# A change to a kernel

A Trainium2 kernel in raw Bass. Each change is traced through the code before it is run; then its result is given, and at the end why.

## The inputs

From the reference program:

~~~python
kernel_name = 'mk_conv_attn_hybrid_d4_conv_nchw256_r2_aa7cbd'
~~~

The reference program's inputs, by name, type and shape:

~~~text
x: float32 [4, 128, 32, 32]
L0_conv_gn_gamma: float32 [128]
L0_conv_gn_beta: float32 [128]
L0_conv_qkv_w: float32 [384, 128]
L0_conv_qkv_b: float32 [384]
L0_conv_proj_w: float32 [128, 128]
L0_conv_proj_b: float32 [128]
L1_conv_w_out: float32 [128, 128]
L1_conv_b_out: float32 [128]
L2_attn_w_qkv: float32 [128, 768]
L2_attn_w_out: float32 [256, 128]
L2_attn_b_out: float32 [128]
L2_ffn_Wr: float32 [128, 8]
L2_ffn_br: float32 [8]
L2_ffn_W1: float32 [8, 128, 128]
L2_ffn_b1: float32 [8, 128]
L2_ffn_g1: float32 [8, 128]
L2_ffn_be1: float32 [8, 128]
L2_ffn_m1: float32 [8, 128]
L2_ffn_v1: float32 [8, 128]
L2_ffn_W2: float32 [8, 128, 128]
L2_ffn_b2: float32 [8, 128]
L2_ffn_g2: float32 [8, 128]
L2_ffn_be2: float32 [8, 128]
L2_ffn_m2: float32 [8, 128]
L2_ffn_v2: float32 [8, 128]
L2_ffn_Wo: float32 [8, 128, 128]
L2_ffn_bo: float32 [8, 128]
L3_attn_g_in_w: float32 [384, 128]
L3_attn_g_in_b: float32 [384]
L3_attn_g_out_w: float32 [128, 128]
L3_attn_g_out_b: float32 [128]
L3_attn_t_in_w: float32 [384, 128]
L3_attn_t_in_b: float32 [384]
L3_attn_t_out_w: float32 [128, 128]
L3_attn_t_out_b: float32 [128]
L3_attn_fus_w1: float32 [256, 256]
L3_attn_fus_b1: float32 [256]
L3_attn_fus_w2: float32 [128, 256]
L3_attn_fus_b2: float32 [128]
L3_attn_ffn_w1: float32 [256, 128]
L3_attn_ffn_b1: float32 [256]
L3_attn_ffn_w2: float32 [128, 256]
L3_attn_ffn_b2: float32 [128]
L3_attn_gn_g: float32 [128]
L3_attn_gn_b: float32 [128]
L3_attn_fn_g: float32 [128]
L3_attn_fn_b: float32 [128]
L3_ffn_W_gat: float32 [128, 16]
L3_ffn_att_src: float32 [4, 4]
L3_ffn_att_dst: float32 [4, 4]
L3_ffn_b_gat: float32 [16]
L3_ffn_ln_gamma: float32 [16]
L3_ffn_ln_beta: float32 [16]
L3_ffn_W1: float32 [4, 128, 256]
L3_ffn_b1: float32 [4, 256]
L3_ffn_W2: float32 [4, 256, 128]
L3_ffn_b2: float32 [4, 128]
L3_ffn_edge_index: int32 [2, 524288]
~~~

## The kernel

This version passes the check below. Parts that the changes do not touch are left out, as marked.

~~~python
import itertools
from contextlib import ExitStack, contextmanager
import concourse.bass as bass
from concourse import mybir
F32 = mybir.dt.float32
BF16 = mybir.dt.bfloat16
I32 = mybir.dt.int32
ALU = mybir.AluOpType
ACT = mybir.ActivationFunctionType
AX = mybir.AxisListType
P = 128
B, IMG = 4, 32
# ... lines 13 to 15 left out
MT = M // P
BANK = 512
NC2 = N // BANK
ROW = 32
E1, E2 = 8, 4
GH, GE = 4, 4
# ... lines 22 to 27 left out
def stage(nc, *names, pool_dma=False):
    with ExitStack() as c:
        sems = [c.enter_context(nc.semaphore(f"{n}_{next(SERIAL)}")) for n in names]
# ... lines 31 to 49 left out
def sbuf(nc, name, shape, dt):
    return nc.sbuf_tensor(f"{name}_{next(SERIAL)}", shape, dt)
# ... lines 52 to 55 left out
    def link(instruction):
        count[0] += 1
        instruction.then_inc(done, 1)
        engine.wait_ge(done, count[0])
# ... lines 60 to 68 left out
    def link(self, instruction):
        self.add(instruction)
        self.wait()
# ... lines 72 to 78 left out
        self.psum, self.ready, self.off = psum, ready, off
# ... lines 80 to 102 left out
def affine(nc, on_act, out, in_, scale=1.0, bias=0.0, func=ACT.Identity):
    if on_act:
        return nc.scalar.activation(out, in_, func, bias=bias, scale=scale)
    return nc.vector.tensor_scalar(out, in_, scale, bias, ALU.mult, ALU.add)
def product_pass(nc, ps, n, product, evacuate, by="ad"):
    ring = ps.shape[1]
    with stage(nc, "product_ready", "off_by_act", "off_by_dve") as (block, ready, by_act, by_dve):
        done = {"a": by_act, "d": by_dve}
        share = {e: [i for i in range(n) if by[i % len(by)] == e] for e in "ad"}
        @block.tensor
        def _(pe):
            for i in range(n):
                if i >= ring:
                    e = by[(i - ring) % len(by)]
                    pe.wait_ge(done[e], share[e].index(i - ring) + 1)
# ... lines 118 to 145 left out
        link(nc.gpsimd.affine_select(out=out, in_=out, compare_op=compare, fill=fill, base=base,
                                     pattern=pattern, channel_multiplier=1))
# ... lines 148 to 156 left out
        link(nc.gpsimd.affine_select(out=view, in_=view, compare_op=ALU.is_ge, fill=0.0,
                                     base=size - 1, pattern=high, channel_multiplier=-1))
# ... lines 159 to 187 left out
C_GN_G, C_GN_B, C_QKV_B, C_PROJ_B, C_L1_B = 0, 1, 2, 5, 6
C_MOE = 7
C_G_IN = C_MOE + 80
C_G_OUT, C_T_IN, C_T_OUT, C_FUS1, C_FFN1, C_B1 = C_G_IN + 3, C_G_IN + 4, C_G_IN + 7, C_G_IN + 8, C_G_IN + 10, C_G_IN + 12
C_N3_G, C_N3_B = C_B1 + 2 * E2, C_B1 + 2 * E2 + 1
def begin(nc, k, w, parts, pad):
    with ExitStack() as c:
# ... lines 195 to 200 left out
        opened = Opening(nc, k, c, 0, parts, h[:], qk[:])
        rows = [(C_GN_G, w["L0_conv_gn_gamma"]), (C_GN_B, w["L0_conv_gn_beta"]), (C_QKV_B, w["L0_conv_qkv_b"]),
                (C_PROJ_B, w["L0_conv_proj_b"]), (C_L1_B, w["L1_conv_b_out"])]
# ... lines 204 to 234 left out
                     for i, name in enumerate(("L3_ffn_att_src", "L3_ffn_att_dst"))]
        images = [(k.x_cm[:, b], w["x"][b].rearrange("c h w -> c (h w)")) for b in range(B)]
        straight += images[1:]
        PRESSING = 2
        n_loads = len(straight) + len(sources) - PRESSING
        tiles = [raw[:, i, :] for i in range(sum(n_tiles))]
        groups = [(tiles[i:i + 4], k.turned[:, i:min(i + 4, len(tiles)), :]) for i in range(0, len(tiles), 4)]
        order = [0, None] + list(range(1, len(groups)))
        (block, cleared, image_in, pressing_in, rows_in, loaded, made, listed, turned, off, v_cleared, chained, scaled,
         *opening_signals) = c.enter_context(stage(
             nc, "cleared", "image_in", "pressing_in", "rows_in", "loaded", "made", "listed", "turned", "off", "v_cleared",
             "chained", "scaled", *Opening.SIGNALS))
        opened.signals(*opening_signals)
        def bank_of(i):
            return ps[:, i % 6]
        @block.gpsimd
        def _(pool):
            nc.gpsimd.memset(table[:], 0.0).then_inc(cleared, 1)
            link = linker(pool, made)
            make_constants(nc, k, link, True)
            nc.gpsimd.memset(k.v_ext[:], 1.0).then_inc(v_cleared, 1)
            nc.gpsimd.memset(pad[:], 0.0).then_inc(v_cleared, 1)
            pool.wait_ge(v_cleared, 2)
            nc.gpsimd.memset(k.stacks[STACK:STACK + 3, 1, 0:3], 1.0).then_inc(v_cleared, 1)
            pool.wait_ge(v_cleared, 3)
            nc.gpsimd.iota(whole[:, 0:1], [[0, 1]], base=0, channel_multiplier=OWNED).then_inc(listed, 1)
            nc.gpsimd.iota(k.tiles[:], [[1, MT]], base=1, channel_multiplier=0,
                           allow_small_or_imprecise_dtypes=True).then_inc(listed, 1)
            make_constants(nc, k, link, False)
        @block.sync
        def _(sp):
            sp.dma_start(*images[0]).then_inc(image_in, 16)
            for out, in_ in straight:
                sp.dma_start(out, in_).then_inc(loaded, 16)
            opened.store(sp)
            start_stacks(sp, k, 32, 0)
            sp.wait_ge(loaded, 16 * n_loads)
        @block.tensor
        def _(pe):
            def turn(i):
                j = order[i]
                if i >= 6:
                    pe.wait_ge(off, i - 5)
                for t, tile in enumerate([table[:]] if j is None else groups[j][0]):
                    last = nc.tensor.transpose(bank_of(i)[:, t * P:(t + 1) * P], tile, k.ident[:])
                last.then_inc(turned, 1)
            pe.wait_ge(made, FIRST_CONSTANTS)
            pe.wait_ge(pressing_in, 16 * PRESSING)
            turn(0)
            pe.wait_ge(rows_in, 16 * len(rows))
            turn(1)
            opened.average(pe)
            for i in range(6):
                opened.product(pe, i)
            pe.wait_ge(loaded, 16 * n_loads)
            for i in range(2, len(order)):
                turn(i)
        def carry_turned(i):
            j = order[i]
            out = k.cols[:].unsqueeze(1) if j is None else groups[j][1]
            return out, bank_of(i)[:, 0:out.shape[1] * P].rearrange("p (k n) -> p k n", n=P)
        @block.scalar
        def _(act):
            def load(i):
                first, source = sum(n_tiles[:i]), sources[i]
                return act.dma_start(raw[:, first:first + n_tiles[i], :].rearrange(
                    "p (r q) n -> p r q n", q=source.shape[1] // P), source.rearrange("(r p) (q n) -> p r q n", p=P, n=P))
            for i in range(PRESSING):
                load(i).then_inc(pressing_in, 16)
            act.wait_ge(cleared, 1)
            for r, a in rows:
                v = as_rows(a)
                act.dma_start(table[r:r + v.shape[0], :], v).then_inc(rows_in, 16)
            for i in range(PRESSING, len(sources)):
                load(i).then_inc(loaded, 16)
            act.wait_ge(made, FIRST_CONSTANTS)
            opened.root(act)
            act.wait_ge(off, 2)
            for j in range(2):
                v = C_MOE + E1 * (4 + 5 * j)
                nc.scalar.activation(k.bn[:, j, 0, :], k.cols[:, v:v + E1], ACT.Sqrt,
                                     bias=k.eps[:, 1:2]).then_inc(scaled, 1)
            for j in range(2):
                for i in range(2):
                    opened.carry_off(act, 2 * j + i)
                opened.round(act, j, 0)
            act.wait_ge(v_cleared, 1)
            opened.carry_off(act, 4)
            opened.round(act, 0, 1)
            opened.round(act, 1, 1)
            opened.carry_off(act, 5)
            start_stacks(act, k, 32, 1)
        @block.vector
        def _(dve):
            link = linker(dve, chained)
            def carry_off(i):
                dve.wait_ge(turned, i + 1)
                nc.vector.tensor_copy(*carry_turned(i)).then_inc(off, 1)
            nc.vector.memset(k.stacks[STACK:STACK + 3, 1, 3:8], 1.0)
            carry_off(0)
            carry_off(1)
            dve.wait_ge(off, 2)
            link(nc.vector.tensor_scalar(k.qb[:, 0:1], k.cols[:, C_QKV_B:C_QKV_B + 1], 32 ** -0.5, None, ALU.mult))
            dve.wait_ge(image_in, 16)
            opened.normalise(dve, link)
            opened.subtract(dve, nc.vector)
            for i in range(2, len(order)):
                carry_off(i)
            dve.wait_ge(off, len(order))
            dve.wait_ge(loaded, 16 * n_loads)
# ... lines 345 to 348 left out
            link(nc.vector.tensor_scalar(k.qb[:, 1:2], k.cols[:, C_G_IN:C_G_IN + 1], 16 ** -0.5, None, ALU.mult))
            link(nc.vector.tensor_scalar(k.qb[:, 4:8], k.cols[:, C_FUS1:C_FUS1 + 4], 0.5, None, ALU.mult))
            link(nc.vector.tensor_tensor(k.wide[:, 1], k.wide[:, 1], k.wide[:, 5], ALU.add))
            link(nc.vector.tensor_scalar(k.qb[:, 3:4], k.cols[:, C_T_IN:C_T_IN + 1], 32 ** -0.5, None, ALU.mult))
# ... lines 353 to 356 left out
            dve.wait_ge(scaled, 2)
            for j in range(2):
                b_, g_, be_, m_ = (k.cols[:, C_MOE + E1 * (i + 5 * j):C_MOE + E1 * (i + 5 * j + 1)] for i in range(4))
                link(nc.vector.reciprocal(k.bn[:, j, 0, :], k.bn[:, j, 0, :]))
                link(nc.vector.tensor_tensor(k.bn[:, j, 0, :], k.bn[:, j, 0, :], g_, ALU.mult))
                link(nc.vector.tensor_tensor(k.bn[:, j, 1, :], b_, m_, ALU.subtract))
                link(nc.vector.tensor_tensor(k.bn[:, j, 1, :], k.bn[:, j, 1, :], k.bn[:, j, 0, :], ALU.mult))
                link(nc.vector.tensor_tensor(k.bn[:, j, 1, :], k.bn[:, j, 1, :], be_, ALU.add))
            make_bounds(nc, k, dve, link, whole, listed)
def group_norm(nc, k, x, out, mean_matrix, gamma, beta):
    with ExitStack() as c:
        stats = c.enter_context(sbuf(nc, "gn_stats", [P, NC2, 6], F32))
        s = c.enter_context(sbuf(nc, "gn_s", [P, 8], F32))
        ps = c.enter_context(psum(nc, "gn_ps", [P, BANK], F32))
        block, chained, ready, averaged, rooted = c.enter_context(stage(nc, "chained", "moments", "averaged", "rooted"))
        @block.vector
        def _(dve):
            link = linker(dve, chained)
# ... lines 375 to 383 left out
            link(nc.vector.reciprocal(s[:, 6:7], s[:, 6:7]))
# ... lines 385 to 398 left out
        def _(act):
            act.wait_ge(ready, 2)
            nc.scalar.activation(s[:, 6:7], s[:, 5:6], ACT.Sqrt, bias=k.eps[:, 0:1]).then_inc(rooted, 1)
def layer_norm(nc, k, x, out, gamma=None, beta=None, ps=None, turned=None):
    with ExitStack() as c:
        stats = c.enter_context(sbuf(nc, "ln_stats", [P, NT, 6], F32))
        s = c.enter_context(sbuf(nc, "ln_s", [P, NT, 2], F32))
        block, chained, collected, ready, rooted, normed, half_ready, turned_ready, off = c.enter_context(stage(
            nc, "chained", "collected", "variance", "rooted", "normed", "half_ready", "turned_ready", "off"))
        HALF = NT // 2
        @block.vector
        def _(dve):
# ... lines 411 to 418 left out
            for t in range(NT):
                nc.vector.tensor_scalar(out[:, t, :], x[:, t, :], s[:, t, 0:1], s[:, t, 1:2], ALU.subtract,
                                        ALU.mult).then_inc(normed, 1)
            if gamma is not None:
                for u in range(2):
                    dve.wait_ge(normed, HALF * (u + 1))
# ... lines 425 to 432 left out
        def _(act):
            act.wait_ge(ready, NT)
            nc.scalar.activation(s[:, :, 1], s[:, :, 1], ACT.Sqrt, bias=k.eps[:, 0:1]).then_inc(rooted, 1)
# ... lines 436 to 438 left out
        if turned is not None:
            @block.tensor
            def _(pe):
                for u in range(2):
                    if gamma is not None:
                        pe.wait_ge(half_ready, u + 1)
                    for t in range(HALF):
                        if gamma is None:
                            pe.wait_ge(normed, HALF * u + t + 1)
# ... lines 448 to 452 left out
WIDTH = {16: 32, 32: 64}
VISIT = {16: 2, 32: 2}
# ... lines 455 to 463 left out
def dense_attention(nc, k, hd, o_cm, bias, w_out, finish, beside=None):
    heads = P // hd
    per = len(STACKS[hd])
    share = 32 // hd
    groups = heads // share
    width, visit = WIDTH[hd], VISIT[hd]
    lag = visit + 1 if visit > 1 else 1
    steps = [(g * share + j, m) for g in range(groups) for m in range(NT) for j in range(share)]
    in_group = share * NT
    probs_ring = visit + 2
# ... lines 474 to 484 left out
    for h in range(share):
        schedule_rows("first", h)
    for s in range(len(steps)):
        r = s + in_group + AHEAD
        schedule(s, tiles(in_group if s == 0 else r, r + 1))
        if (s + 1) % NT == 0 and s + in_group < len(steps):
            schedule_rows(s, (s + in_group) // NT)
    order = {"s": {}, "r": {}}
    for i, item in enumerate(items):
        order[item[0]][i] = len(order[item[0]])
    RING = 3
    with ExitStack() as c:
        ring = c.enter_context(psum(nc, "att_ring", [P, RING, BANK], F32))
        ST = c.enter_context(psum(nc, "att_ST", [P, 2, N], F32))
        O = c.enter_context(psum(nc, "att_O", [P, BANK], F32))
        probs = c.enter_context(sbuf(nc, "att_probs", [P, probs_ring, N], F32))
        if share > 1:
            raw = c.enter_context(sbuf(nc, "att_raw", [P, 2, BANK], F32))
        half_max = c.enter_context(sbuf(nc, "att_half_max", [P, 2, NT, NC2], F32))
# ... lines 504 to 509 stand in the diff
             nc, "ring_ready", "reduced", "rows_off", "chained", "parts_ready", "st_ready", "probs_ready",
             "mixed_ready", "off_by_act", "off_by_dve", "moved_even", "moved_odd", "normed", "biased", "projected",
             "finished", "edges_loaded", "edges_linked", "edges_coded", "edges_chained",
             "edges_folded", "edges_stored"))
        moved = (moved_even, moved_odd)
        OFF_BY_ACT = NC2 if share == 1 else 1
        MOVES = 2 * share * NC2
        ends = {g: (g + 1) * in_group - 1 for g in range(groups)}
        def rows_of_group(x, g, n):
            return x[32 * g:32 * g + 32, n * BANK:(n + 1) * BANK]
        @block.tensor
        def _(pe):
            def bank_free(i):
                if i >= RING:
                    kind = items[i - RING][0]
                    pe.wait_ge(reduced if kind == "s" else rows_off, order[kind][i - RING] + 1)
# ... lines 526 to 541 left out
            def scores_transposed(s):
                h, m = steps[s]
# ... lines 544 to 555 left out
            def mix(v):
                pe.wait_ge(probs_ready, (v + 1) * visit)
                g = v * visit // in_group
                if v * visit % in_group == 0 and g >= 1:
                    pe.wait_ge(off_by_act, OFF_BY_ACT * g)
                    if share == 1:
                        pe.wait_ge(off_by_dve, NC2 * g)
                for s in range(v * visit, (v + 1) * visit):
                    h, m = steps[s]
                    for n in range(NC2):
                        at = width * (NC2 * (h % share) + n)
                        last = nc.tensor.matmul(O[at:at + width, :], k.v_ext[:, m, h, :],
                                                probs[:, s % probs_ring, n * BANK:(n + 1) * BANK], start=(m == 0),
                                                stop=(m == NT - 1), tile_position=(0, at))
                last.then_inc(mixed_ready, 1)
            for loaded in k.stacked:
                pe.wait_ge(loaded, 16 * 6)
# ... lines 573 to 576 left out
            for s in range(len(steps)):
                for i in at_step[s]:
                    scores(i)
                for h in rows_at.get(s, []):
                    shift_rows(h)
                scores_transposed(s)
                if s >= lag and (s - lag) % visit == 0:
                    mix((s - lag) // visit)
# ... lines 585 to 591 stand in the diff
            def rows(h):
                for i in rows_of[h]:
                    n = items[i][2]
                    act.wait_ge(ring_ready, i + 1)
                    nc.scalar.copy(k.stacks[STACK:STACK + 3, 0, per * h + per - 1, n * BANK:(n + 1) * BANK],
                                   ring[STACK:STACK + 3, i % RING, :]).then_inc(rows_off, 1)
            def carry_off(g):
                act.wait_ge(mixed_ready, (ends[g] + 1) // visit)
                if share > 1:
                    if g >= 2:
                        act.wait_ge(moved[g % 2], 16 * MOVES * (g // 2))
                    nc.scalar.copy(raw[:, g % 2], O[:]).then_inc(off_by_act, 1)
                else:
                    for n in range(NC2):
                        nc.scalar.copy(rows_of_group(o_cm, g, n),
                                       O[width * n:width * n + 32, :]).then_inc(off_by_act, 1)
            for h in rows_at["first"]:
                rows(h)
            for s in range(len(steps)):
                for h in rows_at.get(s, []):
                    rows(h)
                act.wait_ge(st_ready, s + 1)
                if s >= probs_ring:
                    act.wait_ge(mixed_ready, (s - probs_ring) // visit + 1)
                nc.scalar.activation(probs[:, s % probs_ring, :], ST[:, s % 2, :], ACT.Exp).then_inc(probs_ready, 1)
# ... lines 617 to 626 stand in the diff
            def maxima(indices):
                for i in indices:
                    _, h, t, n = items[i]
                    dve.wait_ge(ring_ready, i + 1)
                    nc.vector.tensor_reduce(half_max[:, h % 2, t, n:n + 1], ring[:, i % RING], AX.X, ALU.max,
# ... lines 632 to 639 left out
                link(nc.vector.tensor_tensor(a, a, p_[:, :, 0], ALU.subtract))
                link(nc.vector.tensor_copy(p_[:, :, 1], a))
                nc.vector.tensor_tensor(p_[:, :, 2], a, p_[:, :, 1], ALU.subtract).then_inc(parts_ready, 1)
            def carry_off(g):
                dve.wait_ge(mixed_ready, (ends[g] + 1) // visit)
# ... lines 645 to 650 stand in the diff
            for s in range(len(steps)):
                maxima(at_step[s])
# ... lines 653 to 672 stand in the diff
            for n in range(NC2):
                dve.wait_ge(projected, n + 1)
                finish(n, ring[:, n]).then_inc(finished, 1)
        if beside is not None:
            @block.gpsimd
# ... lines 678 to 684 left out
        if share > 1:
            @block.sync
            def _(sp):
                for g in range(groups):
                    sp.wait_ge(off_by_act, g + 1)
                    for n in range(NC2):
                        for j in range(share):
                            at, to = width * (NC2 * j + n), hd * (share * g + j)
                            for half, x in enumerate((o_cm, den)):
                                sp.dma_start(x[to:to + hd, n * BANK:(n + 1) * BANK],
                                             raw[at + half * hd:at + (half + 1) * hd, g % 2, :]).then_inc(moved[g % 2], 16)
# ... lines 696 to 698 left out
class Opening:
    SIGNALS = ("op_moments", "op_averaged", "op_rooted", "op_normed", "op_ready", "op_off", "op_rounded", "op_rest",
# ... lines 701 to 706 left out
    def signals(self, moments, averaged, rooted, normed, ready, off, rounded, rest, split):
        self.moments, self.averaged, self.rooted, self.normed = moments, averaged, rooted, normed
        self.ready, self.off, self.rounded, self.rest, self.split = ready, off, rounded, rest, split
    def normalise(self, dve, link):
        nc, k, s, x = self.nc, self.k, self.s, self.x
        gamma, beta = k.cols[:, C_GN_G:C_GN_G + 1], k.cols[:, C_GN_B:C_GN_B + 1]
# ... lines 713 to 725 left out
        nc.vector.tensor_scalar(self.h, x, s[:, 6:7], s[:, 7:8], ALU.mult, ALU.add).then_inc(self.normed, 1)
# ... lines 727 to 730 left out
    def root(self, act):
        act.wait_ge(self.moments, 2)
        self.nc.scalar.activation(self.s[:, 6:7], self.s[:, 5:6], ACT.Sqrt, bias=self.k.eps[:, 0:1]).then_inc(self.rooted, 1)
    def product(self, pe, i):
        nc, k, bank = self.nc, self.k, self.ps[:, i % 2]
        pe.wait_ge(self.normed, 1)
# ... lines 737 to 745 left out
    def carry_off(self, act, i):
        nc, k, bank = self.nc, self.k, self.ps[:, i % 2]
        act.wait_ge(self.ready, i + 1)
        if i < 4:
            scale, bias = ((32 ** -0.5, k.qb[:, 0:1]), (1.0, k.cols[:, C_QKV_B + 1:C_QKV_B + 2]))[i // 2]
            affine(nc, True, chunk(self.qk[:, i // 2], i % 2), bank, scale, bias).then_inc(self.off, 1)
        else:
            t = 4 * (i - 4)
            affine(nc, True, k.v_ext[:, t:t + 4, :, 0:32], bank.rearrange("p (t h d) -> p t h d", t=4, d=32)).then_inc(self.off, 1)
# ... lines 755 to 772 left out
SPREAD = 5
def local_attention(nc, k, K, H, q, shifted_k, shifted_v, place, spread, w_out, out, mask=None, mirrored=False,
# ... lines 775 to 777 left out
    order = list(range(first, K)) + list(range(first - 1, -1, -1))
    n_a = K - first
    rows_a, rows_b = n_a * H, first * H
    groups = K // SPREAD
# ... lines 782 to 788 left out
    with ExitStack() as c:
        parts = c.enter_context(sbuf(nc, "loc_parts", [P, NT, groups, 3 * GR], BF16))
        att_t = c.enter_context(sbuf(nc, "loc_att_t", [3 * GR, groups, N], BF16))
        with ExitStack() as c2:
# ... lines 793 to 796 left out
            if mirrored:
                R = IMG + 4
                padded = c2.enter_context(sbuf(nc, "loc_padded", [rows_a, R, R], F32))
                moved = c2.enter_context(sbuf(nc, "loc_moved", [rows_b, IMG, R], F32))
# ... lines 801 to 937 left out
            def _(act):
# ... lines 939 to 952 left out
                if mirrored:
                    act.wait_ge(moved_ready, 16 * (n_a - 1))
                    for n in range(NC2):
                        nc.scalar.copy(in_rows_b[:, n * BANK:(n + 1) * BANK].rearrange("p (a b) -> p a b", b=IMG),
                                       moved[:, n * lines:(n + 1) * lines, 0:IMG]).then_inc(rows_b_ready, 1)
# ... lines 958 to 981 left out
        with ExitStack() as c2:
# ... lines 983 to 990 left out
            steps = [(j, n) for j in range(K) for n in range(NC2)]
# ... lines 992 to 1031 left out
            def _(dve):
                for i, (j, n) in enumerate(steps):
# ... lines 1034 to 1039 left out
                    v = shifted_v(order[j], n)
# ... lines 1041 to 1047 left out
def chunk(a, n, size=BANK):
    return a[:, n * size:(n + 1) * size]
# ... lines 1050 to 1065 left out
def first_layers(nc, k, w):
    with ExitStack() as c:
# ... lines 1068 to 1074 left out
        with loop(nc, 0, B - 1) as b:
            finish_attention(nc, k, b, x, edge_index)
            local_attention_of_image(nc, k, b, x, pad, lambda c, h, qk: Opening(nc, k, c, b + 1, parts, h, qk))
        finish_attention(nc, k, LAST_IMAGE, x, edge_index)
        local_attention_of_image(nc, k, LAST_IMAGE, x, pad)
def finish_attention(nc, k, b, x, edge_index):
    with ExitStack() as c:
        o_cm = c.enter_context(sbuf(nc, "l0_o", [P, N], F32))
        dense_attention(nc, k, 32, o_cm, k.cols[:, C_QKV_B + 2:C_QKV_B + 3], k.turned[:, 3, :],
                        lambda n, bank: nc.vector.scalar_tensor_tensor(
                            chunk(x, n), bank, k.cols[:, C_PROJ_B:C_PROJ_B + 1],
                            k.x_cm[:, b, n * BANK:(n + 1) * BANK], ALU.add, ALU.add),
                        beside=EdgeSplit(nc, k, c, edge_index, b))
def local_attention_of_image(nc, k, b, x, pad, opening=None):
    with ExitStack() as c:
        def sb(name, shape):
            return c.enter_context(sbuf(nc, name, shape, F32))
        group_norm(nc, k, x[:], pad[:, 2:2 + IMG, 2:2 + IMG], k.mean4, None, None)
        rows = BANK // IMG
# ... lines 1094 to 1096 left out
        def out(n, acc):
            return nc.vector.scalar_tensor_tensor(chunk(x, n), acc, k.cols[:, C_L1_B:C_L1_B + 1], chunk(x, n),
# ... lines 1099 to 1105 left out
class Linear:
    STAGGER = 190
    TURNED = (80, 500)
    def __init__(self, nc, c):
# ... lines 1110 to 1115 left out
        self.dots, self.mo, self.g, self.bias = (sb(f"l2_{n}", [P, w]) for n, w in (
            ("dots", 2 * P), ("mo", 2 * P), ("g", P), ("bias", P)))
# ... lines 1118 to 1121 left out
def linear_attentions(nc, k):
    with ExitStack() as c:
# ... lines 1124 to 1126 left out
        names = ["turned_0", "turned_1", "turned_off_0", "turned_off_1", "kv_ready", "kv_off", "out_ready_0", "out_ready_1",
                 "out_off_0", "out_off_1", "moments_0", "moments_1", "rooted_0", "rooted_1", "scales_0", "scales_1",
                 "normed_0", "normed_1", "summed", "multiplied", "kv_rooted", "scaled", "dots_ready", "masked", "mo_ready",
                 "mo_off", "g_ready", "g_off", "biased", "bias_ready", "bias_off", "chained"]
# ... lines 1131 to 1134 left out
        turned = [Bank(turn[:, u], *x) for u, x in enumerate(((turned_0, turned_off_0), (turned_1, turned_off_1)))]
# ... lines 1136 to 1138 left out
        normed = [Signal(x, 2) for x in (normed_0, normed_1)]
        summed, scaled, masked = Signal(summed, NT), Signal(scaled, 4), Signal(masked, 2)
        multiplied, kv_rooted, dots_ready, mo_ready, mo_off, g_ready, g_off, biased = (Signal(x, 1) for x in (
# ... lines 1142 to 1145 left out
        def _(pe):
            nc.tensor.matmul(out_ps[:, 0, 0:P], k.ones_row[:], k.rows[0:1, 0, :], start=True, stop=True).then_inc(bias_ready, 1)
            pe.wait_ge(bias_off, 1)
            def transposes(w, b):
                for u in range(2):
                    yield f.TURNED[w] + 10 * u
                    normed[w].wait(pe, b, u + 1)
# ... lines 1153 to 1156 left out
            def program(b):
# ... lines 1158 to 1167 left out
                for q in range(4):
                    yield 280 + 10 * q
                    scaled.wait(pe, b, q + 1)
# ... lines 1171 to 1201 left out
        def _(act):
            act.wait_ge(bias_ready, 1)
            nc.scalar.copy(f.bias[:], out_ps[:, 0, 0:P]).then_inc(bias_off, 1)
            def normalise(w, b, at):
# ... lines 1206 to 1208 left out
                nc.scalar.activation(s[:, :, 1], s[:, :, 1], ACT.Sqrt, bias=k.eps[:, 0:1]).then_inc(rooted[w].sem, 1)
                for u in range(2):
# ... lines 1211 to 1217 left out
                    last.then_inc(normed[w].sem, 1)
# ... lines 1219 to 1253 left out
        def _(dve):
            chain = Chain(dve, chained)
            def norm(w, b, at):
# ... lines 1257 to 1264 left out
                chain.wait()
# ... lines 1266 to 1273 left out
            def program(b):
# ... lines 1275 to 1295 left out
                for q in range(4):
# ... lines 1297 to 1299 left out
                    nc.vector.tensor_tensor(x, x, over, ALU.mult).then_inc(scaled.sem, 1)
# ... lines 1301 to 1306 left out
                for u in range(2):
                    yield 380 + 20 * u
                    bank = outs[u].wait(dve, b)
                    biased.wait(dve, b)
# ... lines 1311 to 1317 left out
        def _(pool):
            pool.wait_ge(bias_off, 1)
            for b in range(B):
                normed[0].wait(pool, b)
                x = k.t_tm[:, b]
                nc.gpsimd.tensor_tensor(x, x, f.bias[:].unsqueeze(1).broadcast_to([P, NT, P]), ALU.add).then_inc(biased.sem, 1)
def mixture_weights(nc, k):
    with ExitStack() as c:
# ... lines 1326 to 1344 left out
        with stage(nc, "chained", "exped") as (block, chained, exped):
# ... lines 1346 to 1357 left out
            def _(act):
                act.wait_ge(chained, 2)
# ... lines 1360 to 1362 left out
def batch_normed_mixtures(nc, k):
    with ExitStack() as c:
# ... lines 1365 to 1372 left out
        (block, hidden_ready, hidden_off, weighed, out_ready, added, mix_out, chained, *sems) = c.enter_context(
# ... lines 1374 to 1417 left out
        def _(act):
            for x in range(runs):
                e = x % E1
                for i in range(4):
                    j, n = divmod(i, 2)
                    act.wait_ge(hidden_ready, 4 * x + i + 1)
                    nc.scalar.activation(chunk(h1, n) if j == 0 else half(x, n), ps[:, (4 * x + i) % HIDDEN], ACT.Relu,
                                         bias=k.bn[:, j, 1, e:e + 1], scale=k.bn[:, j, 0, e:e + 1]).then_inc(hidden_off, 1)
# ... lines 1426 to 1446 left out
        def _(dve):
# ... lines 1448 to 1455 left out
            steps = lists()
# ... lines 1457 to 1467 left out
class Fourth:
    HD, HEADS, SHARE, GROUPS = 16, 8, 2, 4
    IN_GROUP = SHARE * NT
    STEPS = HEADS * NT
    VISIT, PROBS = 2, 4
    RING, HALVES = 2, 3
    AHEAD = 2
    MOVES = 2 * SHARE * NC2
# ... lines 1476 to 1507 left out
        self.o_cm = sb("f_o", [P, N])
        self.den, self.inverse = sb("f_den", [P, N // 16]), sb("f_inverse", [P, N // 16])
# ... lines 1510 to 1515 left out
        self.both = sb("f_both", [P, 2, N])
# ... lines 1517 to 1534 left out
def fourth_layer_stream(nc, k, f, c):
    HD, HEADS, SHARE, GROUPS, IN_GROUP = f.HD, f.HEADS, f.SHARE, f.GROUPS, f.IN_GROUP
    STEPS, VISIT, PROBS, RING, HALVES, TURNS = f.STEPS, f.VISIT, f.PROBS, f.RING, f.HALVES, f.TURNS
    steps = [(b * HEADS + g * SHARE + j, m) for b in range(B) for g in range(GROUPS) for m in range(NT)
# ... lines 1539 to 1559 left out
    order, count = {}, {"s": 0, "r": 0}
    for i, item in enumerate(items):
        order[i] = count[item[0]]
# ... lines 1563 to 1567 left out
    O = c.enter_context(psum(nc, "f_O", [P, BANK], F32))
# ... lines 1569 to 1575 left out
    moved, stacked = (moved_even, moved_odd), (stacked_0, stacked_1, stacked_2, stacked_3)
    def semaphore(name):
        sem = c.enter_context(nc.semaphore(f"{name}_{next(SERIAL)}"))
        f.semaphores.append(sem.num)
        return sem
    def signal(name, each):
        return Signal(semaphore(name), each)
# ... lines 1583 to 1590 left out
    den_in, inverted, inverse_out, share_in, scaled = (signal(n, e) for n, e in (
        ("den_in", 16), ("inverted", 1), ("inverse_out", 16), ("share_in", 16 * HEADS), ("scaled", 1)))
    residual_ready, hid_ready, fused, norm_ready, normed = (signal(n, e) for n, e in (
        ("residual_ready", 2), ("hid_ready", 8), ("fused", 4), ("norm_ready", 3), ("normed", 3 * NT)))
    token_bias, tokens_ready, features_out = signal("token_bias", 1), signal("tokens_ready", 1), signal("features_out", 16)
    dve_pre, dve_local, dve_tail, pool_pre, pool_tail = (
        semaphore(n) for n in ("dve_pre", "dve_local", "dve_tail", "pool_pre", "pool_tail"))
    made, carried, shifted, cleared, laps_reduced, laps_counted = (semaphore(n) for n in (
        "made", "carried", "shifted", "cleared", "laps_reduced", "laps_counted"))
    digits_in, tally_made, hot_ready, multiplied, counted, spread_out, tallied = (semaphore(n) for n in (
# ... lines 1601 to 1626 left out
    def _(pe):
# ... lines 1628 to 1744 left out
        def tail(b):
            xc = k.xn_cm[:, b]
            for n in range(NC2):
                yield 24 + 2 * n
                scaled.wait(pe, b)
# ... lines 1750 to 1757 left out
            for u in range(2):
                yield 56 + 2 * u
                normed.wait(pe, b, 4 * (u + 1))
# ... lines 1761 to 1764 left out
            for u in range(2):
                yield 106 + 2 * u
                normed.wait(pe, b, 2 * NT + 4 * (u + 1))
# ... lines 1768 to 1775 left out
        def ring_free(i):
            if i >= RING:
                kind = items[i - RING][0]
                pe.wait_ge(reduced if kind == "s" else rows_off, order[i - RING] + 1)
# ... lines 1780 to 1799 left out
        def scores_transposed(s, n):
            h, m = steps[s]
            i = NC2 * s + n
            if i == 0:
                pe.wait_ge(made, 2)
# ... lines 1805 to 1812 left out
        def mix(v):
# ... lines 1814 to 1827 left out
            last.then_inc(mixed_ready, 1)
        before, beside = starts(pre, local, tail, first, tally)
# ... lines 1830 to 1850 left out
    def _(act):
# ... lines 1852 to 1859 left out
        def pre(b):
# ... lines 1861 to 1865 left out
            for i in range(4):
                yield 12 + 2 * i
                scale, bias = ((16 ** -0.5, k.qb[:, 1:2]), (1.0, k.cols[:, C_G_IN + 1:C_G_IN + 2]))[i // 2]
                affine(nc, True, chunk(f.qk[:, i // 2], i % 2), x1.wait(act, pre_use(b, 2 + i)), scale,
                       bias).then_inc(x1.off, 1)
# ... lines 1871 to 1879 left out
            for u in range(2):
                yield 20 + 2 * u
                if b == 0 and u == 0:
                    act.wait_ge(made, 1)
                heads = f.v_ext[:, b % 2, 4 * u:4 * u + 4, :, 0:HD]
                affine(nc, True, heads, x1.wait(act, pre_use(b, 6 + u)).rearrange(
# ... lines 1886 to 1892 left out
        def local(b):
            for i in range(6):
# ... lines 1895 to 1897 left out
                if j == 0:
                    affine(nc, True, chunk(f.lq, n), bank, 32 ** -0.5, k.qb[:, 3:4]).then_inc(x1.off, 1)
                else:
                    if b == 0 and i == 2:
                        act.wait_ge(cleared, 1)
                    affine(nc, True, f.pads[:, j - 1, 2 + n * BANK:2 + (n + 1) * BANK], bank, 1.0,
                           k.cols[:, C_T_IN + j:C_T_IN + j + 1]).then_inc(x1.off, 1)
# ... lines 1905 to 1922 left out
            for n in range(NC2):
                yield 65 + 2 * n
                affine(nc, True, chunk(f.both[:, 1], n), x1.wait(act, local_use(b, 20 + n)), 1.0,
                       k.cols[:, C_T_OUT:C_T_OUT + 1]).then_inc(x1.off, 1)
        def bend(b, at, first, bias1):
            for i, (half, n) in enumerate(LAYER):
# ... lines 1929 to 1933 left out
                bias = k.qb[:, bias1 + half:bias1 + half + 1]
                nc.scalar.activation(f.bent[:], bank, ACT.Tanh, bias=bias, scale=0.5)
                yield at + 4 * i + 1
                affine(nc, True, f.straight[:], bank, 0.5, bias).then_inc(x0.off, 1)
        def tail(b):
            xc = k.xn_cm[:, b]
            for n in range(NC2):
# ... lines 1941 to 1943 left out
                affine(nc, True, chunk(f.both[:, 0], n), x0.wait(act, tail_use(b, n)), 1.0,
# ... lines 1945 to 1947 left out
            for u in range(2):
                yield 57 + 2 * u
                affine(nc, True, chunk(xc, u), x0.wait(act, tail_use(b, 8 + u)), k.cols[:, C_N3_G:C_N3_G + 1],
                       k.cols[:, C_N3_B:C_N3_B + 1]).then_inc(x0.off, 1)
# ... lines 1952 to 1970 left out
        def carry_off(group):
            act.wait_ge(mixed_ready, (last_step(group) + 1) // VISIT)
            if group >= 2:
                act.wait_ge(moved[group % 2], 16 * f.MOVES * (group // 2))
            nc.scalar.copy(f.raw[:, group % 2], O[:]).then_inc(o_off, 1)
        before, beside = starts(pre, local, tail)
# ... lines 1977 to 1979 left out
        for s in range(len(steps)):
            for n in range(NC2):
# ... lines 1982 to 1986 left out
                if s >= PROBS and n == 0:
                    act.wait_ge(mixed_ready, (s - PROBS) // VISIT + 1)
# ... lines 1989 to 1998 left out
    def _(dve):
        link = linker(dve, parts_made)
        chain_pre, chain_local, chain_tail = (Chain(dve, x) for x in (dve_pre, dve_local, dve_tail))
        def norm(chain, x, name, at, ready):
# ... lines 2003 to 2008 left out
            chain.wait()
# ... lines 2010 to 2012 left out
            chain.wait()
# ... lines 2014 to 2023 left out
        def local(b):
            K, H = f.WINDOW, f.LOCAL_HEADS
# ... lines 2026 to 2077 left out
        def tail(b):
            yield 14
            den_in.wait(dve, b)
            nc.vector.reciprocal(f.inverse[:], f.den[:]).then_inc(inverted.sem, 1)
# ... lines 2082 to 2109 left out
        def tally():
# ... lines 2111 to 2118 left out
            for s in range(f.TALLIES):
                for g in range(0, 64, per):
                    yield tally_turn(s, g / 64)
                    if g == 0:
                        if s == 0:
                            dve.wait_ge(st_ready, NC2 * len(steps))
                            dve.wait_ge(reduced, count["s"])
                        elif s == 1:
                            dve.wait_ge(mixed_ready, len(steps) // VISIT)
# ... lines 2128 to 2142 left out
        before, beside = starts(pre, local, tail, None, tally, (laps,))
        before.finish()
        dve.wait_ge(carried, 1)
        nc.vector.tensor_tensor(f.o_bias[:], ST[:, 0, 0:1], k.cols[:, C_G_OUT:C_G_OUT + 1], ALU.add).then_inc(shifted, 1)
# ... lines 2147 to 2226 left out
        before, beside = starts(pre, local, tail)
# ... lines 2228 to 2296 left out
        before, beside = starts(pre, local, tail)
# ... lines 2298 to 2312 left out
class Experts:
# ... lines 2314 to 2362 left out
        link = linker(dve, parted)
# ... lines 2364 to 2370 left out
    def bend(self, act, halves, hidden_ready, hidden_off, made, carried):
        nc, k = self.nc, self.k
        def carry_off(i):
            act.wait_ge(made, i + 1)
            x, u = divmod(i, 2)
            b, e = divmod(x, E2)
            nc.scalar.copy(k.y[:, NT * b + 4 * u:NT * b + 4 * u + 4, e, :],
                           self.out_bank(i).rearrange("p (t n) -> p t n", n=P)).then_inc(carried, 1)
        for i in halves:
            x, n = divmod(i, 2)
            e = x % E2
            for half in range(2):
# ... lines 2383 to 2387 left out
                nc.scalar.activation(self.hid[:, i % self.SLOTS, half], self.hidden_bank(g), ACT.Gelu,
                                     bias=k.cols[:, at:at + 1]).then_inc(hidden_off, 1)
# ... lines 2390 to 2418 left out
def fold(nc, link, x, t, out):
    width = out.shape[1]
# ... lines 2421 to 2432 left out
class EdgeSplit:
    def __init__(self, nc, k, c, edge_index, i):
        self.nc, self.k = nc, k
        self.ends = edge_index.rearrange("s (p n) -> s p n", p=P)[:, :, bass.ds(i * PIECE, PIECE)]
# ... lines 2437 to 2450 left out
        link = linker(pool, linked)
# ... lines 2452 to 2460 left out
    def steps(self, dve, chained, coded, folded):
        nc, k = self.nc, self.k
        link = linker(dve, chained)
        dve.wait_ge(coded, 1)
        at = 0
        for width in LAST_WIDTHS:
# ... lines 2467 to 2470 left out
        for width in REST_WIDTHS:
# ... lines 2472 to 2497 left out
class FirstLists:
# ... lines 2499 to 2508 left out
    def steps(self, dve, link, loaded, listed, left):
# ... lines 2510 to 2539 left out
class ClassLists:
# ... lines 2541 to 2547 left out
    def steps(self, dve, link, loaded, listed, left):
# ... lines 2549 to 2571 left out
class OwnerLists:
# ... lines 2573 to 2577 left out
    def steps(self, dve, link, loaded, listed, left):
# ... lines 2579 to 2589 left out
class OwnedSlots:
# ... lines 2591 to 2598 left out
    def steps(self, dve, link, loaded, listed, left):
# ... lines 2600 to 2666 left out
    link(nc.vector.tensor_scalar(scratch, candidates, low, None, ALU.is_gt, ALU.add, accum_out=out))
# ... lines 2668 to 2672 left out
class Taking:
# ... lines 2674 to 2698 left out
    def band(self, dve, link, g, packed, shifted, exped, banded):
# ... lines 2700 to 2706 left out
        top, shift, a_dst, den = (x[:, :, tiles] for x in (k.top, k.shift, e.a_dst, k.den))
# ... lines 2708 to 2863 left out
def choose_experts(nc, k, e, out):
    with ExitStack() as c:
        def sb(name, shape):
            return c.enter_context(sbuf(nc, name, shape, F32))
        sq, scaled = sb("ch_sq", [P, GE, GH, MT]), sb("ch_scaled", [P, GE, GH, MT])
        st, both = sb("ch_st", [P, 6, MT]), sb("ch_both", [P, 3, GH, MT])
# ... lines 2870 to 2874 left out
        (block, chained, rooted, exped, final, chosen, prepared, turned, carried, placed, gated, spread, mixed, added, tokens_turned, summed_by_dve, summed_by_act) = c.enter_context(stage(
             nc, "chained", "rooted", "exped", "final", "chosen", "prepared", "turned", "carried", "placed", "gated",
             "spread", "mixed", "added", "tokens_turned", "summed_by_dve", "summed_by_act"))
        GROUPS = 2 * B
# ... lines 2879 to 2995 left out
        def _(act):
# ... lines 2997 to 3006 left out
            def carry_off(i):
                act.wait_ge(tokens_turned, i // 2 + 1)
                nc.scalar.copy(result(i), ps[:, i]).then_inc(summed_by_act, 1)
# ... lines 3010 to 3028 left out
    e.shift, e.den, e.a_dst = (sb(f"own_{n}", [P, GH, MT]) for n in ("shift", "den", "a_dst"))
# ... lines 3030 to 3045 left out
def build(nc, w, out):
    with ExitStack() as c:
# ... lines 3048 to 3057 left out
        k.top, k.shift, k.den = (sb(f"gat_{n}", [P, GH, MT]) for n in ("top", "shift", "den"))
# ... lines 3059 to 3062 left out
        k.turned = sb("turned", [P, 25, P])
        k.t_g_in, k.t_g_out, k.t_t_in, k.t_t_out, k.t_fus1, k.t_fus2, k.t_ffn1, k.t_ffn2, k.t_q2 = (
            5, 8, 9, 12, 13, 17, 19, 21, 23)
        k.cols, k.qb, k.bn = sb("cols", [P, P]), sb("qb", [P, 8]), sb("bn", [P, 2, 2, E1])
# ... lines 3067 to 3071 left out
        k.stacked = [c.enter_context(nc.semaphore(f"stacked_{g}")) for g in range(2)]
# ... lines 3073 to 3078 left out
        k.lists = [nc.dram_tensor(f"lists_{i}", [P, LIST], F32).ap() for i in range(2)]
# ... lines 3080 to 3120 left out
~~~

## The check

Each version is built for the chip and then run in the instruction-level simulator with its race detector on. The run must end, and the outputs must be finite and agree with the reference within bounds. A version can fail by a data race, a semaphore race, a deadlock, NaN or inf, wrong values, a read of memory that it has not written, or a refusal by the build. The simulator fills memory that was never written with NaN and refuses most reads of bytes that still belong to an earlier tile.

## Change 1, to the kernel above

~~~diff
--- before.py
+++ after.py
@@ -504,6 +504,7 @@
         shift = c.enter_context(sbuf(nc, "att_shift", [P, 2, NT], F32))
         shift_parts = c.enter_context(sbuf(nc, "att_shift_parts", [P, 2, NT, 3], BF16))
         den = c.enter_context(sbuf(nc, "att_den", [P, N], F32))
+        inverse = c.enter_context(sbuf(nc, "att_inverse", [P, BANK], F32))
         (block, ring_ready, reduced, rows_off, chained, parts_ready, st_ready, probs_ready, mixed_ready,
          off_by_act, off_by_dve, moved_even, moved_odd, normed, biased, projected, finished, edges_loaded, edges_linked,
          edges_coded, edges_chained, edges_folded, edges_stored) = c.enter_context(stage(
@@ -585,7 +586,7 @@
             for v in range((len(steps) - lag + visit - 1) // visit, len(steps) // visit):
                 mix(v)
             for n in range(NC2):
-                pe.wait_ge(biased, n + 1)
+                pe.wait_ge(normed, groups * (n + 1))
                 nc.tensor.matmul(ring[:, n], w_out, chunk(o_cm, n), start=True, stop=True).then_inc(projected, 1)
         @block.scalar
         def _(act):
@@ -617,10 +618,6 @@
                 for g in range(groups - 1):
                     if s == ends[g] + visit:
                         carry_off(g)
-            carry_off(groups - 1)
-            for n in range(NC2):
-                act.wait_ge(normed, n + 1)
-                affine(nc, True, chunk(o_cm, n), chunk(o_cm, n), 1.0, bias).then_inc(biased, 1)
         @block.vector
         def _(dve):
             link = linker(dve, chained)
@@ -645,6 +642,16 @@
                 for n in range(NC2):
                     nc.vector.tensor_copy(rows_of_group(den, g, n),
                                           O[width * n + 32:width * (n + 1), :]).then_inc(off_by_dve, 1)
+            def divide(n):
+                link(nc.vector.reciprocal(den[0:32 * (groups - 1), n * BANK:(n + 1) * BANK],
+                                          den[0:32 * (groups - 1), n * BANK:(n + 1) * BANK]))
+                yield
+                dve.wait_ge(off_by_act, OFF_BY_ACT * (groups - 1))
+                x = o_cm[0:32 * (groups - 1), n * BANK:(n + 1) * BANK]
+                nc.vector.tensor_tensor(x, x, den[0:32 * (groups - 1), n * BANK:(n + 1) * BANK],
+                                        ALU.mult).then_inc(normed, groups - 1)
+                yield
+            division = itertools.chain(divide(0), divide(1))
             maxima(at_step["first"])
             if beside is not None:
                 edge_steps = beside.steps(dve, edges_chained, edges_coded, edges_folded)
@@ -653,20 +660,20 @@
                 for g in range(groups - 1):
                     if share == 1 and s == ends[g] + visit:
                         carry_off(g)
+                if s > ends[groups - 2] + visit:
+                    if s == ends[groups - 2] + visit + 1:
+                        dve.wait_ge(off_by_dve, NC2 * (groups - 1))
+                    next(division, None)
                 if beside is not None and s >= EDGES_FROM:
                     for _ in range(1 if s < EDGES_FROM + 4 else 2):
                         next(edge_steps, None)
-            if share == 1:
-                carry_off(groups - 1)
-                dve.wait_ge(off_by_dve, NC2 * groups)
-            else:
-                for both in moved:
-                    dve.wait_ge(both, 16 * MOVES * (groups // 2))
+            for _ in division:
+                pass
+            dve.wait_ge(mixed_ready, len(steps) // visit)
+            link(nc.vector.reciprocal(inverse[:], O[:]))
             for n in range(NC2):
-                link(nc.vector.reciprocal(chunk(den, n), chunk(den, n)))
-                if n == 0 and share == 1:
-                    dve.wait_ge(off_by_act, NC2 * groups)
-                nc.vector.tensor_tensor(chunk(o_cm, n), chunk(o_cm, n), chunk(den, n), ALU.mult).then_inc(normed, 1)
+                nc.vector.tensor_tensor(rows_of_group(o_cm, groups - 1, n), O[width * n:width * n + 32, :],
+                                        inverse[width * n + 32:width * (n + 1), :], ALU.mult).then_inc(normed, 1)
             if beside is not None:
                 for _ in edge_steps:
                     pass
~~~

### Trace

1. The hunks, in order.
   - Hunk 1 adds SBUF `inverse` [P, BANK] F32, 2 KiB per partition.
   - Hunk 2 replaces PE's projection wait, `biased >= n + 1`, with `normed >= groups * (n + 1)`.
   - Hunk 3 removes ACT's `carry_off(groups - 1)`, its waits on `normed`, and the bias pass over `o_cm`.
   - Hunk 4 adds the DVE generator `divide(n)` over partitions 0 to 32*(groups-1) of `den` and `o_cm`, with `.then_inc(normed, groups - 1)`.
   - Hunk 5 steps that generator inside the DVE step loop, drains it, waits on `mixed_ready`, takes a reciprocal of `O` into `inverse`, and writes the last group's rows of `o_cm` straight from `O`, `normed` +1 per half.

2. Constants. The printed caller is `dense_attention(nc, k, 32, ...)`, so heads = 128/32 = 4, share = 32/32 = 1, groups = 4, width = 64 and visit = 2. From IMG = 32, N is 1024 tokens, so NC2 = 2 and NT = 8. `in_group` is 8 and `steps` has 32 entries. `ends` is {0: 7, 1: 15, 2: 23, 3: 31}, `lag` is 3 and OFF_BY_ACT is 2.

3. Hunk 1: does `inverse` receive its bytes before a read? `link(nc.vector.reciprocal(inverse[:], O[:]))` writes all 128 partitions, and `link` waits for its completion before the two `tensor_tensor` reads. The 2 KiB growth is small. This use closes.

4. Hunk 5, the loop. `carry_off(g)` on DVE runs for g = 0, 1, 2 at s = 9, 17, 25. The division begins where `s > ends[2] + 2`, that is s = 26, after `dve.wait_ge(off_by_dve, 6)`. Three carries with two increments each give exactly 6, so the wait is met and `den` rows 0 to 95 have landed. The chain has four yields: s = 26 does the reciprocal of half 0, s = 27 the multiply of half 0, s = 28 the reciprocal of half 1, s = 29 the multiply of half 1. At s = 30 and 31 `next(division, None)` finds nothing left.

5. Is the multiply ordered with ACT's copies into `o_cm`? It waits `off_by_act >= 2 * 3 = 6`. ACT's carries for groups 0 to 2 give 6 increments at the same steps 9, 17 and 25. That read is ordered, and the reciprocal was linked before it. Rows 0 to 95 are sound.

6. Are the operands of the last-group product legal? For n = 0 it reads `O[0:32, :]` in PSUM and `inverse[32:64, :]` in SBUF and writes `o_cm` rows 96 to 127. For n = 1 it reads `O[64:96]` and `inverse[96:128]`. There is one PSUM tensor and one SBUF tensor. The Trainium skill's VectorE page limits the quadrant rule to two SBUF inputs, and its PSUM page allows one PSUM tensor input, so neither rule is broken. `v_ext` was set to 1.0 before its first 32 columns were overwritten, so the second 32 rows of each 64 hold the denominators. The wait `mixed_ready >= 16` equals 32/2 mixes, so `O` is complete. No operand fault appears.

7. Removal of ACT's last carry. Rows 96 to 127 of `o_cm` were written by ACT `carry_off(3)`. Now the only writer is the pair of DVE products after the loop. Any reader of those rows therefore has to wait for them.

8. Hunk 2: does PE's wait cover those products? The increments of `normed`, in DVE program order:
   - half 0 of rows 0 to 95: +3, value 3 (s = 27);
   - half 1 of rows 0 to 95: +3, value 6 (s = 29);
   - last group, n = 0: +1, value 7;
   - last group, n = 1: +1, value 8.

   PE waits for 4 before the matmul of half 0 and for 8 before half 1. The second wait is right: 8 needs all four. The first is not: 4 is passed as soon as the value goes from 3 to 6, at the second division, which covers half 1 of groups 0 to 2 and nothing of the last group.

9. Could another wait on PE hold the first projection matmul? PE runs the remaining mixes: `range((32 - 3 + 1) // 2, 16)` is `range(15, 16)`, so `mix(15)`, which waits `probs_ready >= 32`. Next come the `normed` wait and the matmul into `ring[:, 0]`. PE has no wait on its own `mixed_ready` or on the last product. DVE must first see `mixed_ready` 16, then do the 512-column reciprocal of `O` and only then write row group 3. DVE's divisions do not depend on `mix(15)`, so `normed` can stand at 6 when PE arrives. Even if DVE is late, the wait is released at 6, ahead of the reciprocal and product behind it in DVE order.

10. What does that matmul read? `chunk(o_cm, 0)` is all 128 partitions by columns 0 to 511, rows 96 to 127 included. `o_cm` is allocated in `finish_attention` for each call. On the first image nothing has written those rows under that name; the bytes are either never written or left from the opening's released buffers. DVE's later write of the same bytes is also unordered with this read. The read itself comes first: the write waits for the last mix and for a whole reciprocal.

11. Hunk 3's bias. The removed affine added `bias`, the V part of the QKV bias, and `v_ext` is evacuated with bias 0. `finish` adds only C_PROJ_B. No replacement appears in the diff. Whether the drawn bias is zero is decided by input lines that are left out, so wrong values from this are possible and come later in any case.

12. Do the raised increments matter? The Trainium skill's overview says compute semaphores increment by 1; whether the builder refuses `then_inc(normed, 3)` is not shown, so nothing rests on it.

13. Weighing. The certain fault is the threshold 4, which the partial increments of both halves satisfy at 6, before group 3 exists in `o_cm`. The first projection should read rows 96 to 127 before their only write. In time order the unfilled read is met before the conflicting write, so a read of memory not yet written is the forecast, with the same pair reported as a data race as the close alternative. The lost bias ranks below both.

Verdict before the run: it reads memory that it has not written, or goes out of bounds (chance of passing: 4 in 100).

### Result

The version read memory that it had not written, or went out of bounds.

~~~text
RuntimeError: Attempt to read data for sbuf tensor l0_o_81 (id: 64) accessed memory that's potentially conflicting with
  - table_50 (line 195, 
~~~

## Trying a fix

Step 8 found it: threshold 4 passes at 6. `l0_o_81` is `o_cm`, unwritten in rows 96 to 127; line 195 belongs to `table_50`, and the message is cut. PE needs 7, then 8. The `bias` lost in step 11 is mended by DVE adds, keeping ACT's pass away.

~~~diff
--- before.py
+++ after.py
@@ -587,5 +587,5 @@
                 mix(v)
             for n in range(NC2):
-                pe.wait_ge(normed, groups * (n + 1))
+                pe.wait_ge(normed, NC2 * (groups - 1) + n + 1)
                 nc.tensor.matmul(ring[:, n], w_out, chunk(o_cm, n), start=True, stop=True).then_inc(projected, 1)
         @block.scalar
@@ -649,6 +649,6 @@
                 dve.wait_ge(off_by_act, OFF_BY_ACT * (groups - 1))
                 x = o_cm[0:32 * (groups - 1), n * BANK:(n + 1) * BANK]
-                nc.vector.tensor_tensor(x, x, den[0:32 * (groups - 1), n * BANK:(n + 1) * BANK],
-                                        ALU.mult).then_inc(normed, groups - 1)
+                link(nc.vector.tensor_tensor(x, x, den[0:32 * (groups - 1), n * BANK:(n + 1) * BANK], ALU.mult))
+                nc.vector.tensor_scalar(x, x, bias[0:32 * (groups - 1), :], None, ALU.add).then_inc(normed, groups - 1)
                 yield
             division = itertools.chain(divide(0), divide(1))
@@ -673,6 +673,8 @@
             link(nc.vector.reciprocal(inverse[:], O[:]))
             for n in range(NC2):
-                nc.vector.tensor_tensor(rows_of_group(o_cm, groups - 1, n), O[width * n:width * n + 32, :],
-                                        inverse[width * n + 32:width * (n + 1), :], ALU.mult).then_inc(normed, 1)
+                x = rows_of_group(o_cm, groups - 1, n)
+                link(nc.vector.tensor_tensor(x, O[width * n:width * n + 32, :],
+                                             inverse[width * n + 32:width * (n + 1), :], ALU.mult))
+                nc.vector.tensor_scalar(x, x, bias[32 * (groups - 1):32 * groups, :], None, ALU.add).then_inc(normed, 1)
             if beside is not None:
                 for _ in edge_steps:
~~~

Counts 3, 6, 7, 8 make 7 the first value that includes all rows of half 0, and 8 adds half 1. Each bias add waits for its linked product and carries the increment, so PE reads biased rows. No space is added. The remaining risk is a fault that the early stop hid, perhaps in the direct product from `O` or the increment of 3; it looks small. Chance of passing: 86 in 100.

The patched version passed the check.

The run confirms the patched version under the check; it was not run on a chip. It cures the read: 7 and 8 wait for every product and add of their half. Whether the lost bias alone would fail is open. ACT's bias pass stays away, but its work becomes four DVE adds, each behind a link. Restoring ACT's pass, with ACT waiting for `normed` 7 and 8 and PE waiting on `biased`, was another place to mend; ACT's old wait for `normed >= n + 1` would pass too early under the new counts.

## Why change 1 failed

The rule comes from the code: `wait_ge` on a counter proves only the increments that must have been made to reach its threshold. Before the change, ACT wrote the last rows in `carry_off(groups - 1)`, and `biased` came after that copy, so each half had its own count over all rows. A chip has the same fault: no wait holds the first matmul back until the last group's product, so stale rows can enter the projection (not run).

The trace in hindsight. The forecast was right, by the right cause. Steps 8 to 10 decided it, and they hold.

Step 10 left open "never written or left from the opening's released buffers"; the message shows the latter. Step 12's doubt is settled for this build: the kernel reached execution with `.then_inc(normed, groups - 1)`, and the patched version, which keeps that increment, passed.

Step 11 named the lost V bias and left its effect to input lines that are left out. The first run stopped earlier, and the patched version adds the bias again, so no run shows what its loss alone would do.

To carry over. When a change splits one producer into several that raise the same semaphore, list the value after each increment and check that every wait's threshold can be reached only after all the bytes its reader takes.
